# A change to a kernel

A Trainium2 kernel in Tile for eight cores. Each change is traced through the code before it is run; then its result is given, and at the end why.

## The inputs

From the reference program:

~~~python
kernel_name = 'mk_decoder_postln_d1_seqx_r4_5d1401'
~~~

The reference program's inputs, by name, type and shape, before any split over the cores:

~~~text
x: bfloat16 [32, 112, 256]
ctx_1024: bfloat16 [32, 375, 256]
L0_attn_Wq: bfloat16 [256, 256]
L0_attn_bq: bfloat16 [256]
L0_attn_Wk: bfloat16 [256, 256]
L0_attn_bk: bfloat16 [256]
L0_attn_Wv: bfloat16 [256, 256]
L0_attn_bv: bfloat16 [256]
L0_attn_Wo: bfloat16 [256, 256]
L0_attn_bo: bfloat16 [256]
L0_xattn_in_proj_weight: bfloat16 [768, 256]
L0_xattn_in_proj_bias: bfloat16 [768]
L0_xattn_out_proj_weight: bfloat16 [256, 256]
L0_xattn_out_proj_bias: bfloat16 [256]
L0_xattn_lambda_q1: bfloat16 [8]
L0_xattn_lambda_k1: bfloat16 [8]
L0_xattn_lambda_q2: bfloat16 [8]
L0_xattn_lambda_k2: bfloat16 [8]
L0_ffn_gate_w: bfloat16 [8, 256]
L0_ffn_w1: bfloat16 [8, 1024, 256]
L0_ffn_w2: bfloat16 [8, 256, 1024]
L0_ffn_w3: bfloat16 [8, 1024, 256]
~~~

## The kernel

This version passes the check below.

~~~python
import numpy as np
import concourse.bass as bass
import concourse.tile as tile
from concourse import mybir
from concourse.dve_ops import TENSOR_MUL_SAT
BF = mybir.dt.bfloat16
F32 = mybir.dt.float32
ALU = mybir.AluOpType
ACT = mybir.ActivationFunctionType
AX = mybir.AxisListType
NB, T, D, S = 4, 112, 256, 375
NT = NB * T
NS = NB * S
E, F = 8, 1024
EPS = 1e-5
def input_shard_spec():
    m = ("core_a", "core_b", "hbm")
    return {"x": (m, None, None), "ctx_1024": (m, None, None)}
def _const_table():
    t = np.zeros((128, 4 + 2 + 128 + 128), np.float32)
    r = np.arange(128)
    for j in range(4):
        t[:, j] = (r % 32) // 8 == j
    for j in range(2):
        t[:, 4 + j] = (r % 32) // 16 == j
    t[:, 6:134] = np.eye(128)
    t[:, 134:] = np.triu(np.ones((128, 128)), 1)
    return t
def kernel(tc, ins, outs):
    nc = tc.nc
    x, ctx = ins["x"], ins["ctx_1024"]
    out = outs[0]
    V, A, G, PE = nc.vector, nc.scalar, nc.gpsimd, nc.tensor
    with (
        tc.sbuf_pool(name="per", bufs=1) as sp,
        tc.sbuf_pool(name="wk", bufs=2) as wk,
    ):
        at_cm = tc.sbuf_pool(name="at", bufs=1)
        at = at_cm.__enter__()
        def tload(name, src, cols):
            t = at.tile([128, 2, cols], BF, name=name)
            nc.sync.dma_start_transpose(out=t[:], in_=src)
            return t
        xflat = x[:, :, :].flatten_outer_dims()
        cflat = ctx[:, :, :].flatten_outer_dims()
        xT = tload("xT", xflat, NT)
        WqT = tload("WqT", ins["L0_attn_Wq"][:, :], 256)
        WkT = tload("WkT", ins["L0_attn_Wk"][:, :], 256)
        WvT = tload("WvT", ins["L0_attn_Wv"][:, :], 256)
        ipT = tload("ipT", ins["L0_xattn_in_proj_weight"][:, :], 768)
        ctxT = at.tile([128, 2, 1504], BF, name="ctxT")
        nc.sync.dma_start_transpose(out=ctxT[:, :, 0:1488], in_=cflat[0:1488, :])
        WoT = tload("WoT", ins["L0_attn_Wo"][:, :], 256)
        ctail = tload("ctail", cflat[1484:1500, :], 16)
        opT = tload("opT", ins["L0_xattn_out_proj_weight"][:, :], 256)
        def expert(pool, e):
            ts = [pool.tile([128, *sh], BF, name=f"{n}T{e}") for n, sh in (("w1", (2, F)), ("w3", (2, F)), ("w2", (8, D)))]
            for t, n in zip(ts, ("w1", "w3", "w2")):
                nc.sync.dma_start_transpose(out=t[:], in_=ins["L0_ffn_" + n][e, :, :])
            return ts
        wT = [expert(sp, e) for e in range(E - 1)]
        table = nc.inline_tensor(_const_table())
        bcol = sp.tile([128, 4, 2], BF, name="bcol")
        ipb = ins["L0_xattn_in_proj_bias"]
        nc.scalar.dma_start(out=bcol[:, 0], in_=ins["L0_attn_bq"][:].rearrange("(g p) -> p g", p=128))
        nc.scalar.dma_start(out=bcol[:, 1], in_=ins["L0_attn_bk"][:].rearrange("(g p) -> p g", p=128))
        xn = at.tile([T, NB, D], BF, name="xn")
        nc.scalar.dma_start(out=xn[:], in_=x[:, :, :].rearrange("b t d -> t b d"))
        nc.scalar.dma_start(out=bcol[:, 2:4], in_=ipb[0:512].rearrange("(j g p) -> p j g", p=128, j=2))
        brow = sp.tile([128, 4, D], BF, name="brow")
        cmask = sp.tile([128, 6], F32, name="cmask")
        nc.gpsimd.dma_start(out=cmask[:], in_=table[:, 0:6])
        nc.gpsimd.dma_start(out=brow[:, 0], in_=ins["L0_attn_bv"][:].partition_broadcast(128))
        nc.gpsimd.dma_start(out=brow[:, 2], in_=ins["L0_attn_bo"][:].partition_broadcast(128))
        ident = sp.tile([128, 128], BF, name="ident")
        nc.gpsimd.dma_start(out=ident[:], in_=table[:, 6:134])
        nc.gpsimd.dma_start(out=brow[:, 1], in_=ipb[512:768].partition_broadcast(128))
        nc.gpsimd.dma_start(out=brow[:, 3], in_=ins["L0_xattn_out_proj_bias"][:].partition_broadcast(128))
        def fill(ap, v, eng=G):
            eng.memset(ap, v)
        bcf = sp.tile([128, 4, 2], F32, name="bcf")
        V.tensor_copy(bcf[:, 0:2], bcol[:, 0:2])
        V.tensor_copy(bcf[:, 2:4], bcol[:, 2:4])
        bkm = sp.tile([128, 2], F32, name="bkm")
        V.tensor_scalar(out=bkm[:], in0=cmask[:, 4:6], scalar1=bcf[:, 1, 1:2], scalar2=None, op0=ALU.mult)
        Vs = at.tile([T, NB, 16, 17], BF, name="Vs")
        Vc = at.tile([128, NB * 3, 16, 17], BF, name="Vc")
        NE = 6
        ebuf = [at.tile([128, 2 * 448 + 16], BF, name=f"eb{i}") for i in range(NE + 4)]
        qT = at.tile([128, 2, NT + 16], BF, name="qT")
        Kbd = at.tile([128, 2, 2, NT], BF, name="Kbd")
        KcT = at.tile([128, 2, 1504], BF, name="KcT")
        Qbd = at.tile([128, 2, 4, NT], BF, name="Qbd")
        xres = at.tile([T, NB, D], BF, name="xres")
        x1b = at.tile([T, NB, D], BF, name="x1b")
        x1r = at.tile([T, NB, D], BF, name="x1r")
        x1T = at.tile([128, 2, NT], BF, name="x1T")
        x2b = sp.tile([128, NB, D], BF, name="x2b")
        sid = sp.tile([128, NB, E], F32, name="sid")
        x2T = sp.tile([128, 2, NT], BF, name="x2T")
        gT = sp.tile([128, 2, E], BF, name="gT")
        rall = sp.tile([T, NB, 48], F32, name="rall")
        mhalf = sp.tile([T, 1], F32, name="mhalf")
        fill(mhalf[:], -0.5)
        one = sp.tile([T, 1], F32, name="one")
        fill(one[:], 1.0)
        eps = sp.tile([T, 1], F32, name="eps")
        fill(eps[:], EPS)
        fill(qT[:, :, NT:], 0.0)
        for i in range(NE + 4):
            fill(ebuf[i][:, 896:], 0.0)
        fill(Vs[:, :, :, 16:17], 1.0)
        fill(Vc[:, :, :, 16:17], 1.0)
        fill(KcT[:, :, 1500:], 0.0)
        fill(ctxT[:, :, 1500:], 0.0)
        fill(x2b[96:], 0.0)
        fill(sid[96:], 0.0)
        ones = sp.tile([T, 128], BF, name="ones")
        fill(ones[:], 1.0)
        iota = sp.tile([128, 2 * NT], mybir.dt.float16, name="iota")
        G.iota(iota[:], pattern=[[1, 2 * NT]], base=1, channel_multiplier=0, allow_small_or_imprecise_dtypes=True)
        for b in range(NB):
            G.tensor_tensor(out=xres[:, b], in0=xn[:, b], in1=brow[:T, 2], op=ALU.add)
        ectr = [0]
        def next_e():
            t = ebuf[ectr[0] % NE]
            ectr[0] += 1
            return t
        def ln_stats(r):
            st = wk.tile([T, 6], F32, name="st", bufs=4)
            mv = wk.tile([T, 2], F32, name="mv", bufs=4)
            rs = wk.tile([T, 1], F32, name="rs", bufs=4)
            V.bn_stats(out=st[:], in_=r)
            V.bn_aggr(out=mv[:], in_=st[:])
            V.tensor_scalar(out=mv[:, 1:2], in0=mv[:, 1:2], scalar1=EPS, scalar2=None, op0=ALU.add)
            G.tensor_tensor(out=rs[:], in0=mv[:, 1:2], in1=mhalf[:], op=ALU.pow)
            return mv, rs
        def ln(r, ob):
            ln_apply(r, ob, *ln_stats(r))
        def ln_apply(r, ob, mv, rs):
            V.tensor_scalar(out=ob, in0=r, scalar1=mv[:, 0:1], scalar2=rs[:, 0:1], op0=ALU.subtract, op1=ALU.mult)
        with tc.psum_pool(name="ps", bufs=1) as pp:
            edge = [0]
            def ms(shape, dt=F32):
                if edge[0]:
                    return wide(shape, dt)
                return pp.tile(shape, dt, name="x", bufs=2)
            def wide(shape, dt=F32):
                return pp.tile(shape, dt, name="sc", bufs=3)
            def sc():
                return pp.tile([128, 2, 512], F32, name="sc", bufs=3)
            def transpose_tokens(src, dst, al=None):
                pt = (al or ms)([128, 2, T], BF)
                for k in range(2):
                    PE.transpose(pt[:, k, :], src[:, k * 128:(k + 1) * 128], ident[:T, :T])
                V.tensor_copy(dst, pt[:])
            def warm(n):
                p = sc()
                for _ in range(n):
                    PE.matmul(p[:, 0, 0:448], wz[:, 0:128], wz[:], start=True, stop=True)
            wz = at.tile([128, 448], BF, name="wz")
            V.memset(wz[:], 0.0)
            warm(10)
            pq = sc()
            for g in range(2):
                for k in range(2):
                    PE.matmul(pq[:, g, 0:NT], WqT[:, k, g * 128:(g + 1) * 128], xT[:, k, :], start=k == 0, stop=k == 1)
            for g in range(2):
                A.activation(qT[:, g, 0:NT], pq[:, g, 0:NT], ACT.Identity, bias=bcf[:, 0, g:g + 1])
            pk = sc()
            for g in range(2):
                for k in range(2):
                    PE.matmul(pk[:, g, 0:NT], WkT[:, k, g * 128:(g + 1) * 128], xT[:, k, :], start=k == 0, stop=k == 1)
            V.scalar_tensor_tensor(
                out=Kbd[:, 0], in0=pk[:, 0, 0:NT].unsqueeze(1).broadcast_to([128, 2, NT]), scalar=bcf[:, 1, 0:1],
                in1=cmask[:, 4:6].unsqueeze(2).broadcast_to([128, 2, NT]), op0=ALU.add, op1=ALU.mult,
            )
            for i in range(2):
                A.activation(Kbd[:, 1, i], pk[:, 1, 0:NT], ACT.Identity, bias=bkm[:, i:i + 1], scale=cmask[:, 4 + i:5 + i])
            def self_scores(b):
                es = []
                for g in range(2):
                    for h2 in range(2):
                        if (g * 2 + h2) % 2 == 0:
                            e = ebuf[(b * 2 if b < 2 else NE + (b - 2) * 2) + g]
                        p = sc()
                        for q in range(2):
                            rows = slice(64 * h2 + 32 * q, 64 * h2 + 32 * q + 32)
                            PE.matmul(p[:, q, 0:224], qT[rows, g, b * T:b * T + 128], Kbd[rows, g, :, b * T:(b + 1) * T], start=True, stop=True)
                        A.activation(e[:T, h2 * 448:(h2 + 1) * 448].rearrange("p (q n) -> p q n", q=2), p[:T, :, 0:224], ACT.Exp, scale=1.0 / 16)
                    es.append(e)
                return es
            def out_proj(o, w, res, al=None, held=False):
                al = al or ms
                oT = wk.tile([128, 2, T], BF, name="oT", bufs=4)
                transpose_tokens(o, oT[:], al)
                yield 1
                p = al([T, D])
                for k in range(2):
                    PE.matmul(p[:], oT[:, k, :], w[:, k, :], start=k == 0, stop=k == 1 and not held)
                if held:
                    PE.matmul(p[:], ident[:T, :T], res, start=False, stop=True)
                    return p
                r = wk.tile([T, D], F32, name="r", bufs=4)
                V.tensor_tensor(out=r[:], in0=p[:], in1=res, op=ALU.add)
                return r
            def self_av(b, es):
                o = at.tile([T, D], BF, name=f"os{b}")
                av = pp.tile([128, 16, 17], F32, name="x", bufs=2)
                first = True
                for g in range(2):
                    for blk in range(4):
                        for j in range(2):
                            h = g * 8 + blk * 2 + j
                            off = blk * 224 + j * 112
                            PE.matmul(av[:, h], es[g][:T, off:off + 128], Vs[:, b, h, :], start=first, stop=True, skip_group_check=True)
                            first = False
                V.reciprocal(rall[:, b, 32:48], av[:T, :, 16])
                V.tensor_tensor(
                    out=o[:].rearrange("p (h d) -> p h d", d=16), in0=av[:T, :, 0:16],
                    in1=rall[:, b, 32:48].unsqueeze(2).broadcast_to([T, 16, 16]), op=ALU.mult,
                )
                return o
            def self_out(b, o, al=None):
                r = yield from out_proj(o[:], WoT, xres[:, b], al)
                mv, rs = ln_stats(r[:])
                yield -3
                ln_apply(r[:], x1b[:, b], mv, rs)
                yield 1
                transpose_tokens(x1b[:, b], x1T[:, :, b * T:(b + 1) * T], al)
                G.tensor_tensor(out=x1r[:, b], in0=x1b[:, b], in1=brow[:T, 3], op=ALU.add)
                yield 1
                p = (al or ms)([128, 2, T])
                for g in range(2):
                    for k in range(2):
                        PE.matmul(p[:, g], ipT[:, k, g * 128:(g + 1) * 128], x1T[:, k, b * T:(b + 1) * T], start=k == 0, stop=k == 1)
                for g in range(2):
                    V.scalar_tensor_tensor(
                        out=Qbd[:, g, :, b * T:(b + 1) * T],
                        in0=p[:, g].unsqueeze(1).broadcast_to([128, 4, T]), scalar=bcf[:, 2, g:g + 1],
                        in1=cmask[:, 0:4].unsqueeze(2).broadcast_to([128, 4, T]), op0=ALU.add, op1=ALU.mult,
                    )
                yield 1
            def self_v(b2):
                p = sc()
                for i in range(2):
                    b = b2 * 2 + i
                    for k in range(2):
                        PE.matmul(p[:T, i, 0:D], xT[:, k, b * T:(b + 1) * T], WvT[:, k, :], start=k == 0, stop=k == 1)
                for i in range(2):
                    V.tensor_tensor(
                        out=Vs[:, b2 * 2 + i, :, 0:16], in0=p[:T, i, 0:D].rearrange("p (h d) -> p h d", d=16),
                        in1=brow[:T, 0].rearrange("p (h d) -> p h d", d=16), op=ALU.add,
                    )
            def ctx_keys(j):
                p = sc()
                for g in range(2):
                    for k in range(2):
                        PE.matmul(p[:, g, 0:500], ipT[:, k, 256 + g * 128:256 + (g + 1) * 128], ctxT[:, k, j * 500:(j + 1) * 500], start=k == 0, stop=k == 1)
                for g in range(2):
                    A.activation(KcT[:, g, j * 500:(j + 1) * 500], p[:, g, 0:500], ACT.Identity, bias=bcf[:, 3, g:g + 1])
            def ctx_values(u):
                p = sc()
                for i in range(2):
                    for k in range(2):
                        PE.matmul(p[:, i, 0:D], ctxT[:, k, (u + i) * 125:(u + i) * 125 + 128], ipT[:, k, 512:768], start=k == 0, stop=k == 1)
                V.tensor_tensor(
                    out=Vc[:, u:u + 2, :, 0:16], in0=p[:, :, 0:D].rearrange("p i (h d) -> p i h d", d=16),
                    in1=brow[:, 1].rearrange("p (h d) -> p h d", d=16).unsqueeze(1).broadcast_to([128, 2, 16, 16]), op=ALU.add,
                )
            def run(gen):
                for _ in gen:
                    pass
            def keys_late(j, g):
                p = ms([128, 500])
                for k in range(2):
                    PE.matmul(p[:], ipT[:, k, 256 + g * 128:256 + (g + 1) * 128], ctxT[:, k, j * 500:(j + 1) * 500], start=k == 0, stop=k == 1)
                V.tensor_scalar(out=KcT[:, g, j * 500:(j + 1) * 500], in0=p[:], scalar1=bcf[:, 3, g:g + 1], scalar2=None, op0=ALU.add)
            def values_late(u):
                p = ms([128, D])
                for k in range(2):
                    PE.matmul(p[:], ctxT[:, k, u * 125:u * 125 + 128], ipT[:, k, 512:768], start=k == 0, stop=k == 1)
                V.tensor_tensor(
                    out=Vc[:, u, :, 0:16], in0=p[:].rearrange("p (h d) -> p h d", d=16),
                    in1=brow[:, 1].rearrange("p (h d) -> p h d", d=16), op=ALU.add,
                )
            es = [self_scores(0)]
            self_v(0)
            os_ = [self_av(0, es[0])]
            run(self_out(0, os_[0]))
            es += [self_scores(1)]
            V.tensor_copy(ctxT[:, :, 1488:1500], ctail[:, :, 4:16])
            ctx_keys(0)
            es += [self_scores(2)]
            ctx_values(0)
            ctx_keys(1)
            os_ += [self_av(1, es[1])]
            es += [self_scores(3)]
            ctx_values(2)
            ctx_values(4)
            self_v(1)
            gn = sp.tile([E, D], BF, name="gn")
            nc.gpsimd.dma_start(out=gn[:], in_=ins["L0_ffn_gate_w"][:, :])
            lamv = sp.tile([128, 4, 8], BF, name="lamv")
            for i, n in enumerate(("q1", "k1", "q2", "k2")):
                nc.gpsimd.dma_start(out=lamv[:, i], in_=ins["L0_xattn_lambda_" + n][:].partition_broadcast(128))
            tri = sp.tile([128, 128], BF, name="tri")
            nc.gpsimd.dma_start(out=tri[:], in_=table[:, 134:])
            lp = sp.tile([128, 2, 8], F32, name="lp")
            ls = sp.tile([128, 2], F32, name="ls")
            cf = sp.tile([128, 2], F32, name="cf")
            lv = lamv[:].rearrange("p (a b) c -> p a b c", b=2)
            V.tensor_tensor(out=lp[:], in0=lv[:, :, 0], in1=lv[:, :, 1], op=ALU.mult)
            V.tensor_reduce(out=ls[:], in_=lp[:], axis=AX.X, op=ALU.add)
            A.activation(ls[:], ls[:], ACT.Exp)
            G.memset(cf[:, 0:1], 0.8)
            V.scalar_tensor_tensor(out=cf[:, 1:2], in0=ls[:, 1:2], scalar=-0.2, in1=ls[:, 0:1], op0=ALU.add, op1=ALU.subtract)
            V.tensor_scalar(out=cf[:, 1:2], in0=cf[:, 1:2], scalar1=0.8, scalar2=None, op0=ALU.mult)
            pg = ms([128, 2, E], BF)
            for k in range(2):
                PE.transpose(pg[:, k, :], gn[:, k * 128:(k + 1) * 128], ident[:E, :E])
            V.tensor_copy(gT[:], pg[:])
            M = sp.tile([T, NB, E], BF, name="M")
            R = route_tiles(sp)
            Pe = sp.tile([128, E, 2, NT], BF, name="P")
            Pl = {0: wk.tile([128, 2, NT], BF, name="Pl")}
            def P(e, b):
                return Pe[:, e, b] if b < 2 else Pl[e][:, b - 2]
            dummy = sp.tile([T, 1], F32, name="dummy")
            io8 = sp.tile([T, 2, E], mybir.dt.uint32, name="io8")
            G.iota(io8[:], pattern=[[0, 2], [1, E]], base=0, channel_multiplier=0)
            def scores(b, g, c, h2):
                p = sc()
                for q in range(2):
                    blk = h2 * 2 + q
                    rows = slice(32 * blk, 32 * blk + 32)
                    PE.matmul(p[:, q, 0:448], KcT[rows, g, b * S + c * 125:b * S + c * 125 + 128], Qbd[rows, g, :, b * T:(b + 1) * T], start=True, stop=True)
                return p
            def exps(p):
                e = next_e()
                A.activation(e[:125, 0:896].rearrange("p (q n) -> p q n", q=2), p[:125, :, 0:448], ACT.Exp, scale=8.0 ** -0.5)
                return e
            avs, ob = {}, {}
            def values(e, b, g, c, h2):
                if c == 0 and h2 == 0:
                    avs[b, g] = pp.tile([128, 16, 17], F32, name="x", bufs=2)
                av = avs[b, g]
                for q in range(2):
                    for j in range(4):
                        h = (h2 * 2 + q) * 2 + j // 2
                        off = q * 448 + j * 112
                        PE.matmul(av[:, h * 2 + j % 2], e[:125, off:off + 128], Vc[:125, b * 3 + c, g * 8 + h, :], start=c == 0 and h2 == 0 and q == 0 and j == 0, stop=c == 2, skip_group_check=True)
                if c == 2 and h2 == 1:
                    norm(b, g, av)
            def norm(b, g, av):
                if g == 0:
                    ob[b] = wk.tile([T, D], BF, name="o")
                rr = rall[:, b, g * 16:(g + 1) * 16]
                rc = wk.tile([T, 8, 2], F32, name="rc")
                t = wk.tile([T, 16, 17], F32, name="t")
                V.tensor_copy(t[:], av[:T])
                V.reciprocal(rr, t[:, :, 16])
                V.tensor_tensor(out=rc[:], in0=rr.rearrange("p (h s) -> p h s", s=2), in1=cf[:T].unsqueeze(1).broadcast_to([T, 8, 2]), op=ALU.mult)
                t0 = t[:, :, 0:16]
                V.tensor_tensor(out=t0, in0=t0, in1=rc[:].rearrange("p h s -> p (h s)").unsqueeze(2).broadcast_to([T, 16, 16]), op=ALU.mult)
                t2 = t0.rearrange("p (h s) d -> p h s d", s=2)
                V.tensor_tensor(out=ob[b][:, g * 128:(g + 1) * 128].rearrange("p (h d) -> p h d", d=16), in0=t2[:, :, 1], in1=t2[:, :, 0], op=ALU.add)
            def cross_out(b, al=None):
                al = al or ms
                last = b == NB - 1
                yield 0 if last else 3
                r = yield from out_proj(ob[b][:], opT, x1r[:, b], al, last)
                mv, rs = ln_stats(r[:])
                yield -3
                ln_apply(r[:], x2b[:T, b], mv, rs)
                yield 1
                transpose_tokens(x2b[:T, b], x2T[:, :, b * T:(b + 1) * T], al)
                yield 1
                gs = al([T, E])
                for k in range(2):
                    PE.matmul(gs[:], x2T[:, k, b * T:(b + 1) * T], gT[:, k, :], start=k == 0, stop=k == 1)
                route_top(nc, R, b, gs, io8, M[:, b])
                yield 2
                rk = al([T, E])
                PE.matmul(rk[:], tri[:T, :T], M[:, b], start=True, stop=b == 0)
                for bb in range(b):
                    PE.matmul(rk[:], ones[:, :T], M[:, bb], start=False, stop=bb == b - 1)
                if last:
                    counts(al)
                V.scalar_tensor_tensor(out=sid[:T, b], in0=rk[:], scalar=1.0, in1=M[:, b], op0=ALU.add, op1=ALU.mult)
                yield 0
                if last:
                    V.tensor_scalar(out=cnt[:], in0=cp[0][:], scalar1=1.0, scalar2=None, op0=ALU.max)
                    for bb in (2, 3):
                        select(V, 0, bb)
                    V.tensor_copy(pf[0][:, 1:], cp[0][:])
                V.tensor_scalar(out=R["rk"][:, b], in0=rk[:], scalar1=1.0, scalar2=None, op0=ALU.add)
                if b < 2:
                    for e in range(E):
                        if e % 2 == 0:
                            yield -1
                        select(V, e, b)
            def select(eng, e, b):
                eng.tensor_scalar(out=P(e, b), in0=iota[:, 0:NT], scalar1=sid[:, b, e:e + 1], scalar2=None, op0=ALU.is_equal)
            cnt = sp.tile([128, E], mybir.dt.int32, name="cnt")
            pf = [sp.tile([128, E + 1], F32, name=f"pf{i}") for i in range(4)]
            for t in pf:
                G.memset(t[:, 0:1], 0.0)
            cp = []
            def counts(al):
                cp.append(al([128, E]))
                for b in range(NB):
                    PE.matmul(cp[0][:], ones[:], M[:, b], start=b == 0, stop=b == NB - 1)
            units = [(b, g, c, h2) for b in range(NB) for g in range(2) for c in range(3) for h2 in range(2)]
            n = len(units)
            chains = []
            eng = mybir.EngineType
            with tc.manual_schedule(engines={eng.PE, eng.Activation, eng.DVE, eng.Pool}):
                es_, done = [], 0
                now = [0]
                def tick():
                    now[0] += 1
                    busy = False
                    for ch in list(chains):
                        if ch[1] <= now[0] and (ch[2] or not busy):
                            busy = busy or not ch[2]
                            lag = next(ch[0], None)
                            if lag is None:
                                chains.remove(ch)
                            else:
                                ch[1:] = [now[0] + abs(lag), lag < 0]
                def start(gen):
                    chains.append([gen, now[0], False])
                def av_upto(last):
                    nonlocal done
                    while done <= last and done < n:
                        u = units[done]
                        values(es_[done], *u)
                        done += 1
                        if done % 12 == 0 and done < n:
                            start(cross_out(u[0]))
                def queries(b):
                    o = self_av(b, es[b])
                    yield 2
                    yield from self_out(b, o)
                def context():
                    for g in range(2):
                        keys_late(2, g)
                        yield 1
                    for u in range(6, 12):
                        values_late(u)
                        yield 1
                start(self_out(1, os_[1]))
                start(queries(2))
                start(context())
                start(queries(3))
                for p in range(0, n, 2):
                    ps = [scores(*units[p]), scores(*units[p + 1])]
                    tick()
                    edge[0] = 0
                    es_ += [exps(q) for q in ps]
                    av_upto(p - 2)
                    edge[0] = done > 0 and done % 6 == 0
                    tick()
                edge[0] = 0
                A.activation(dummy[:], mhalf[:], ACT.Silu)
                av_upto(n)
                last = cross_out(NB - 1, wide)
                while True:
                    more = next(last, None) is not None
                    for ch in list(chains):
                        if next(ch[0], None) is None:
                            chains.remove(ch)
                    if not more and not chains:
                        break
        at_cm.__exit__(None, None, None)
        late_cm = tc.sbuf_pool(name="late", bufs=1)
        late = late_cm.__enter__()
        mine = late.tile([T, NB, D], BF, name="mine")
        with tc.psum_pool(name="ps2", bufs=1) as pp:
            def sh(eng, i, dims):
                r = eng.shape_register(i)
                eng.move_shape([r], [dims])
                return r
            pr, ar, vr = {}, {}, {}
            def regs(e):
                for eng, d in ((V, vr), (PE, pr), (A, ar)):
                    d[e] = sh(eng, e, [(1, eng.value_load(cnt[0:1, e:e + 1]))])
            yc = late.tile([128, 2, 3 * NT], BF, name="yc")
            yt = [late.tile([128, 2, 512], BF, name=f"yt{i}") for i in range(2)]
            PwT = late.tile([128, 7, NT + 16], BF, name="PwT")
            wT.append(expert(late, E - 1))
            every = late.tile([T, NB, 8, D], BF, name="every")
            Pw = late.tile([T, NB, 2, 2 * NT], BF, name="Pw")
            ysm = late.tile([128, 7, D], BF, name="ysm")
            off = sp.tile([128, E + 1], mybir.dt.int32, name="off")
            slot = sp.tile([T, NB, 2], F32, name="slot")
            cs = sp.tile([T, NB, E], F32, name="cs")
            z8 = sp.tile([T, NB, 2, E], F32, name="z8")
            xs = {}
            def dispatch(e, k):
                if k == 0:
                    xs[e] = late.tile([128, 2, 512], BF, name="xs", bufs=2)
                xg = pp.tile([128, 512], F32, name="xg", bufs=1)
                for b in range(NB):
                    PE.matmul(xg[:, 0:NT].shape_from_register(pr[e]), x2b[:, b, k * 128:(k + 1) * 128], P(e, b).shape_from_register(pr[e]), start=b == 0, stop=b == NB - 1)
                if k == 0 or e > 0:
                    A.activation(xs[e][:, k, 0:NT].shape_from_register(ar[e]), xg[:, 0:NT].shape_from_register(ar[e]), ACT.Copy)
                else:
                    V.tensor_copy(xs[e][:, k, 0:NT].shape_from_register(vr[e]), xg[:, 0:NT].shape_from_register(vr[e]))
            def prefix():
                for i, d in enumerate((1, 2, 4)):
                    G.tensor_copy(pf[i + 1][:, 0:d], pf[i][:, 0:d])
                    G.tensor_tensor(out=pf[i + 1][:, d:], in0=pf[i][:, d:], in1=pf[i][:, :E + 1 - d], op=ALU.add)
                G.tensor_copy(off[:], pf[3][:])
                G.tensor_tensor(out=cs[:], in0=R["rk"][:], in1=pf[3][:T, 0:E].unsqueeze(1).broadcast_to([T, NB, E]), op=ALU.add)
                G.tensor_tensor(out=z8[:], in0=R["oh"][:], in1=cs[:].unsqueeze(2).broadcast_to([T, NB, 2, E]), op=ALU.mult)
            def weights(b, i):
                V.tensor_scalar(out=Pw[:, b, i], in0=iota[:T, :], scalar1=slot[:, b, i:i + 1], scalar2=R["rz"][:, b, i:i + 1], op0=ALU.is_equal, op1=ALU.mult)
                if i == 1:
                    G.tensor_tensor(out=Pw[:, b, 0], in0=Pw[:, b, 0], in1=Pw[:, b, 1], op=ALU.add)
            def weights_t(w):
                pt = pp.tile([128, NT], BF, name="xg", bufs=1)
                for b in range(NB):
                    PE.transpose(pt[:, b * T:(b + 1) * T], Pw[:, b, 0, w * 128:(w + 1) * 128], ident[:T, :T])
                A.activation(PwT[:, w, 0:NT], pt[:], ACT.Copy)
            def second(e, f, h, y):
                for d in range(2):
                    PE.matmul(y[d][:].shape_from_register(pr[e]), wT[e][2][:, f, d * 128:(d + 1) * 128], h[:].shape_from_register(pr[e]), start=f == 0, stop=f == 7)
                if f == 7:
                    t = yt[e % 2]
                    A.activation(t[:, 0, 0:NT].shape_from_register(ar[e]), y[0][:].shape_from_register(ar[e]), ACT.Copy)
                    if e == E - 1:
                        V.tensor_copy(t[:, 1, 0:NT].shape_from_register(vr[e]), y[1][:].shape_from_register(vr[e]))
                    else:
                        A.activation(t[:, 1, 0:NT].shape_from_register(ar[e]), y[1][:].shape_from_register(ar[e]), ACT.Copy)
                    o = G.value_load(off[0:1, e:e + 1], min_val=0, max_val=2 * NT)
                    G.tensor_copy(yc[:, :, bass.ds(o, NT)], t[:, :, 0:NT])
            windows = {(4, 6): 0, (5, 0): 1, (5, 6): 2, (6, 0): 3, (6, 6): 4, (7, 0): 5, (7, 3): 6}
            eng = mybir.EngineType
            with tc.manual_schedule(engines={eng.PE, eng.Activation, eng.DVE, eng.Pool}):
                regs(0)
                dispatch(0, 0)
                dispatch(0, 1)
                prefix()
                for t in yt:
                    G.memset(t[:], 0.0)
                G.memset(PwT[:, :, NT:], 0.0)
                rw = route_weights(nc, R)
                regs(1)
                pend, step, hold = [], 0, 0
                for e in range(E):
                    y = [pp.tile([128, NT], F32, name=f"y{d}", bufs=1) for d in range(2)]
                    for f in range(8):
                        step += 1
                        fs = slice(f * 128, (f + 1) * 128)
                        h1 = pp.tile([128, NT], F32, name="h1", bufs=2)
                        h3 = pp.tile([128, NT], F32, name="h3", bufs=3)
                        for hh, w in ((h1, wT[e][0]), (h3, wT[e][1])):
                            for k in range(2):
                                PE.matmul(hh[:].shape_from_register(pr[e]), w[:, k, fs], xs[e][:, k, 0:NT].shape_from_register(pr[e]), start=k == 0, stop=k == 1)
                        s = late.tile([128, NT], BF, name="s", bufs=3)
                        A.activation(s[:].shape_from_register(ar[e]), h1[:].shape_from_register(ar[e]), ACT.Silu)
                        h = late.tile([128, NT], BF, name="h", bufs=7)
                        V.custom_op(TENSOR_MUL_SAT, out=h[:].shape_from_register(vr[e]), in0=s[:].shape_from_register(vr[e]), in1=h3[:].shape_from_register(vr[e]), s0=3.3e38, s1=-3.3e38)
                        pend.append((e, f, h, y))
                        for _ in range(2):
                            if len(pend) > 3 and (pend[0][1] > 0 or step >= hold):
                                if pend[0][1] == 7:
                                    hold = step + 2
                                second(*pend.pop(0))
                        if e + 1 < E:
                            if f == 0:
                                Pl[e + 1] = wk.tile([128, 2, NT], BF, name="Pl")
                                for b in (2, 3):
                                    V.tensor_scalar(out=P(e + 1, b).shape_from_register(vr[e + 1]), in0=iota[:, 0:NT].shape_from_register(vr[e + 1]), scalar1=sid[:, b, e + 1:e + 2], scalar2=None, op0=ALU.is_equal)
                            if f in (2, 4):
                                dispatch(e + 1, f // 2 - 1)
                        if e == 0:
                            next(rw, None)
                        if f == 5 and e + 2 < E:
                            regs(e + 2)
                        if (e, f) == (0, 5):
                            V.tensor_reduce(out=slot[:], in_=z8[:], axis=AX.X, op=ALU.add)
                        if f == 6 and e < NB:
                            weights(e, 0)
                        if f == 1 and 0 < e <= NB:
                            weights(e - 1, 1)
                        if (e, f) in windows:
                            weights_t(windows[e, f])
                for q in pend:
                    second(*q)
                for i in range(5):
                    warm = pp.tile([128, NT], F32, name="xg", bufs=1)
                    PE.matmul(warm[:], ident[:], PwT[:, i, 0:NT], start=True, stop=True)
                for w in range(7):
                    pt = pp.tile([128, D], BF, name=("h1", "h3")[w % 2], bufs=2 + w % 2)
                    for d in range(2):
                        PE.transpose(pt[:, d * 128:(d + 1) * 128], yc[:, d, w * 128:(w + 1) * 128], ident[:])
                    (V.tensor_copy if w % 2 else A.copy)(ysm[:, w], pt[:])
                A.activation(dummy[:], mhalf[:], ACT.Sqrt, bias=one[:])
                ps = {}
                for b in range(NB):
                    p = ps[b] = pp.tile([128, D], F32, name=("h1", "h3")[b % 2], bufs=2 + b % 2)
                    for w in range(7):
                        PE.matmul(p[:], PwT[:, w, b * T:b * T + 128], ysm[:, w], start=w == 0, stop=False)
                    PE.matmul(p[:T], ident[:T, :T], x2b[:T, b], start=False, stop=True)
                st = [wk.tile([T, 6], F32, name=f"fs{b}") for b in range(NB)]
                mv = [wk.tile([T, 2], F32, name=f"fm{b}") for b in range(NB)]
                sd = [wk.tile([T, 1], F32, name=f"fd{b}") for b in range(NB)]
                def stats(b):
                    V.bn_stats(out=st[b][:], in_=ps[b][:T])
                    V.bn_aggr(out=mv[b][:], in_=st[b][:])
                    A.activation(sd[b][:], mv[b][:, 1:2], ACT.Sqrt, bias=eps[:])
                def final(b):
                    V.reciprocal(sd[b][:], sd[b][:])
                    ln_apply(ps[b][:T], mine[:, b], mv[b], sd[b])
                stats(0)
                for b in range(NB):
                    if b + 1 < NB:
                        stats(b + 1)
                    final(b)
            with tc.collective(replica_groups=[list(range(8))], shared_outs=[every[:, b] for b in range(NB)], sems=NB) as cc:
                for b in range(NB):
                    cc.remote_dma_broadcast_einops(every[:, b], mine[:, b], remote_sem=cc.sems[b], repeat="R p f -> S p R f")
                for b in range(NB):
                    cc.wait_inc(cc.sems[b], 16, acquire=[every[:, b]])
                    (nc.sync if b % 2 == 0 else nc.scalar).dma_start(out=out[:, :, :].rearrange("(r b) t d -> b t r d", r=8)[b], in_=every[:, b])
        late_cm.__exit__(None, None, None)
def route_tiles(sp):
    t = lambda n, *sh: sp.tile([T, NB, *sh], F32, name=f"r{n}")
    r = dict(s=t("s", E), ng=t("ng", E), m=t("m", 8), oh=t("oh", 2, E), fac=t("fac", 2, E), d=t("d", 2, E),
             keep=t("keep", 2, E), ex=t("ex", 2, E), z=t("z", 2), rz=t("rz", 2), rk=t("rk", E))
    r["ix"] = sp.tile([T, NB, 8], mybir.dt.uint32, name="rix")
    return r
def route_top(nc, r, b, gs, io8, M):
    V = nc.vector
    oh = r["oh"][:, b]
    V.max(out=r["m"][:, b], in_=gs[:])
    V.max_index(out=r["ix"][:, b], in_max=r["m"][:, b], in_values=gs[:])
    V.tensor_tensor(out=oh, in0=io8[:], in1=r["ix"][:, b, 0:2].unsqueeze(2).broadcast_to([T, 2, E]), op=ALU.is_equal)
    V.tensor_tensor(out=M, in0=oh[:, 0], in1=oh[:, 1], op=ALU.add)
    V.tensor_copy(r["s"][:, b], gs[:])
def route_weights(nc, r):
    V, A = nc.vector, nc.scalar
    s, d, fac, keep, ex, oh = r["s"], r["d"], r["fac"], r["keep"], r["ex"], r["oh"]
    mb = r["m"][:, :, 0:2].unsqueeze(3).broadcast_to([T, NB, 2, E])
    V.scalar_tensor_tensor(out=r["ng"][:], in0=s[:], scalar=-1.0, in1=s[:], op0=ALU.mult, op1=ALU.max)
    V.tensor_tensor(out=d[:], in0=mb, in1=s[:].unsqueeze(2).broadcast_to([T, NB, 2, E]), op=ALU.subtract)
    V.tensor_tensor(out=fac[:], in0=mb, in1=r["ng"][:].unsqueeze(2).broadcast_to([T, NB, 2, E]), op=ALU.max)
    yield
    V.scalar_tensor_tensor(out=keep[:], in0=fac[:], scalar=0.02, in1=d[:], op0=ALU.mult, op1=ALU.is_ge)
    V.tensor_scalar(out=d[:], in0=d[:], scalar1=0.0, scalar2=None, op0=ALU.max)
    V.tensor_tensor(out=keep[:, :, 1], in0=keep[:, :, 1], in1=oh[:, :, 0], op=ALU.subtract)
    yield
    A.activation(ex[:], d[:], ACT.Tanh, scale=0.5)
    yield
    V.tensor_scalar(out=d[:], in0=ex[:], scalar1=1.0, scalar2=None, op0=ALU.add)
    V.tensor_scalar(out=ex[:], in0=ex[:], scalar1=-1.0, scalar2=1.0, op0=ALU.mult, op1=ALU.add)
    V.reciprocal(d[:], d[:])
    V.tensor_tensor(out=ex[:], in0=ex[:], in1=keep[:], op=ALU.mult)
    yield
    V.tensor_tensor(out=ex[:], in0=ex[:], in1=d[:], op=ALU.mult)
    V.tensor_reduce(out=r["z"][:], in_=ex[:], axis=AX.X, op=ALU.add)
    yield
    V.reciprocal(r["rz"][:], r["z"][:])
~~~

## The check

Each version is built for the chip and then run in the instruction-level simulator with its race detector on. The run must end, and the outputs must be finite and agree with the reference within bounds. A version can fail by a data race, a semaphore race, a deadlock, NaN or inf, wrong values, a read of memory that it has not written, or a refusal by the build. The simulator fills memory that was never written with NaN and refuses most reads of bytes that still belong to an earlier tile. Tile gives a tile its slot at its first write; tiles of one tag take their slots in the order in which the code first writes them, while other ready work may be reordered; a deadlock over slots is found when the kernel is built. The race detector takes semaphore waits and drains, with what follows from them, as order. Queue order serves between TensorE's matmuls and transposes, except in the row-tile case below; on another engine it does not order a compute instruction's write after an earlier compute instruction's read, whatever the distance. It also counts as data races, when nothing orders them, two engines on one PSUM bank and 32-partition quadrant, reads included; two matmuls from different row tiles of one tiling mode into one bank and quadrant; and two Pool instructions in which different Q7 cores both read or both write the same 16 partitions, the cores being counted from each operand's start partition. A wait on an engine's compute instruction covers its earlier compute instructions. Most reads of SBUF or PSUM bytes last written under another tensor's name are refused, padding included.

## Change 1, to the kernel above

~~~diff
--- before.py
+++ after.py
@@ -88,7 +88,7 @@
         NE = 6
         ebuf = [at.tile([128, 2 * 448 + 16], BF, name=f"eb{i}") for i in range(NE + 4)]
         qT = at.tile([128, 2, NT + 16], BF, name="qT")
-        Kbd = at.tile([128, 2, 2, NT], BF, name="Kbd")
+        Kbd = [at.tile([128, 2, NT], BF, name=f"Kbd{g}") for g in range(2)]
         KcT = at.tile([128, 2, 1504], BF, name="KcT")
         Qbd = at.tile([128, 2, 4, NT], BF, name="Qbd")
         xres = at.tile([T, NB, D], BF, name="xres")
@@ -160,23 +160,24 @@
                     PE.matmul(p[:, 0, 0:448], wz[:, 0:128], wz[:], start=True, stop=True)
             wz = at.tile([128, 448], BF, name="wz")
             V.memset(wz[:], 0.0)
-            warm(10)
+            warm(8)
             pq = sc()
             for g in range(2):
                 for k in range(2):
                     PE.matmul(pq[:, g, 0:NT], WqT[:, k, g * 128:(g + 1) * 128], xT[:, k, :], start=k == 0, stop=k == 1)
             for g in range(2):
                 A.activation(qT[:, g, 0:NT], pq[:, g, 0:NT], ACT.Identity, bias=bcf[:, 0, g:g + 1])
-            pk = sc()
+            pk = [ms([128, NT]) for _ in range(2)]
             for g in range(2):
                 for k in range(2):
-                    PE.matmul(pk[:, g, 0:NT], WkT[:, k, g * 128:(g + 1) * 128], xT[:, k, :], start=k == 0, stop=k == 1)
+                    PE.matmul(pk[g][:], WkT[:, k, g * 128:(g + 1) * 128], xT[:, k, :], start=k == 0, stop=k == 1)
             V.scalar_tensor_tensor(
-                out=Kbd[:, 0], in0=pk[:, 0, 0:NT].unsqueeze(1).broadcast_to([128, 2, NT]), scalar=bcf[:, 1, 0:1],
+                out=Kbd[0][:], in0=pk[0][:].unsqueeze(1).broadcast_to([128, 2, NT]), scalar=bcf[:, 1, 0:1],
                 in1=cmask[:, 4:6].unsqueeze(2).broadcast_to([128, 2, NT]), op0=ALU.add, op1=ALU.mult,
             )
             for i in range(2):
-                A.activation(Kbd[:, 1, i], pk[:, 1, 0:NT], ACT.Identity, bias=bkm[:, i:i + 1], scale=cmask[:, 4 + i:5 + i])
+                A.activation(Kbd[1][:, i], pk[1][:], ACT.Identity, bias=bkm[:, i:i + 1], scale=cmask[:, 4 + i:5 + i])
+            warm(6)
             def self_scores(b):
                 es = []
                 for g in range(2):
@@ -186,7 +187,7 @@
                         p = sc()
                         for q in range(2):
                             rows = slice(64 * h2 + 32 * q, 64 * h2 + 32 * q + 32)
-                            PE.matmul(p[:, q, 0:224], qT[rows, g, b * T:b * T + 128], Kbd[rows, g, :, b * T:(b + 1) * T], start=True, stop=True)
+                            PE.matmul(p[:, q, 0:224], qT[rows, g, b * T:b * T + 128], Kbd[g][rows, :, b * T:(b + 1) * T], start=True, stop=True)
                         A.activation(e[:T, h2 * 448:(h2 + 1) * 448].rearrange("p (q n) -> p q n", q=2), p[:T, :, 0:224], ACT.Exp, scale=1.0 / 16)
                     es.append(e)
                 return es
@@ -194,7 +195,7 @@
                 al = al or ms
                 oT = wk.tile([128, 2, T], BF, name="oT", bufs=4)
                 transpose_tokens(o, oT[:], al)
-                yield 1
+                yield 2
                 p = al([T, D])
                 for k in range(2):
                     PE.matmul(p[:], oT[:, k, :], w[:, k, :], start=k == 0, stop=k == 1 and not held)
@@ -226,10 +227,10 @@
                 mv, rs = ln_stats(r[:])
                 yield -3
                 ln_apply(r[:], x1b[:, b], mv, rs)
-                yield 1
+                yield 2
                 transpose_tokens(x1b[:, b], x1T[:, :, b * T:(b + 1) * T], al)
                 G.tensor_tensor(out=x1r[:, b], in0=x1b[:, b], in1=brow[:T, 3], op=ALU.add)
-                yield 1
+                yield 2
                 p = (al or ms)([128, 2, T])
                 for g in range(2):
                     for k in range(2):
@@ -240,7 +241,7 @@
                         in0=p[:, g].unsqueeze(1).broadcast_to([128, 4, T]), scalar=bcf[:, 2, g:g + 1],
                         in1=cmask[:, 0:4].unsqueeze(2).broadcast_to([128, 4, T]), op0=ALU.add, op1=ALU.mult,
                     )
-                yield 1
+                yield 2
             def self_v(b2):
                 p = sc()
                 for i in range(2):
@@ -289,16 +290,12 @@
             os_ = [self_av(0, es[0])]
             run(self_out(0, os_[0]))
             es += [self_scores(1)]
-            V.tensor_copy(ctxT[:, :, 1488:1500], ctail[:, :, 4:16])
             ctx_keys(0)
             es += [self_scores(2)]
             ctx_values(0)
             ctx_keys(1)
             os_ += [self_av(1, es[1])]
             es += [self_scores(3)]
-            ctx_values(2)
-            ctx_values(4)
-            self_v(1)
             gn = sp.tile([E, D], BF, name="gn")
             nc.gpsimd.dma_start(out=gn[:], in_=ins["L0_ffn_gate_w"][:, :])
             lamv = sp.tile([128, 4, 8], BF, name="lamv")
@@ -373,9 +370,9 @@
                 mv, rs = ln_stats(r[:])
                 yield -3
                 ln_apply(r[:], x2b[:T, b], mv, rs)
-                yield 1
+                yield 2
                 transpose_tokens(x2b[:T, b], x2T[:, :, b * T:(b + 1) * T], al)
-                yield 1
+                yield 2
                 gs = al([T, E])
                 for k in range(2):
                     PE.matmul(gs[:], x2T[:, k, b * T:(b + 1) * T], gT[:, k, :], start=k == 0, stop=k == 1)
@@ -420,10 +417,11 @@
                 now = [0]
                 def tick():
                     now[0] += 1
-                    busy = False
+                    busy = 0
+                    most = 2 if now[0] <= 24 else 1
                     for ch in list(chains):
-                        if ch[1] <= now[0] and (ch[2] or not busy):
-                            busy = busy or not ch[2]
+                        if ch[1] <= now[0] and (ch[2] or busy < most):
+                            busy += not ch[2]
                             lag = next(ch[0], None)
                             if lag is None:
                                 chains.remove(ch)
@@ -440,21 +438,31 @@
                         if done % 12 == 0 and done < n:
                             start(cross_out(u[0]))
                 def queries(b):
+                    if b == 2:
+                        self_v(1)
+                        yield 2
                     o = self_av(b, es[b])
                     yield 2
                     yield from self_out(b, o)
                 def context():
-                    for g in range(2):
-                        keys_late(2, g)
-                        yield 1
-                    for u in range(6, 12):
+                    for u in range(2, 12):
+                        if u == 6:
+                            for g in range(2):
+                                keys_late(2, g)
+                                yield 2
                         values_late(u)
-                        yield 1
+                        yield 2
+                V.tensor_copy(ctxT[:, :, 1488:1500], ctail[:, :, 4:16])
                 start(self_out(1, os_[1]))
+                start(context())
                 start(queries(2))
-                start(context())
+                asked = {2: chains[-1]}
                 start(queries(3))
+                asked[3] = chains[-1]
                 for p in range(0, n, 2):
+                    if p in (24, 36):
+                        while asked[p // 12] in chains:
+                            tick()
                     ps = [scores(*units[p]), scores(*units[p + 1])]
                     tick()
                     edge[0] = 0
~~~

### Trace

1. The hunks in order.
- `Kbd` becomes two SBUF tiles `Kbd0`, `Kbd1` of [128, 2, NT], with the same total bytes.
- `warm(10)` becomes `warm(8)`. `pk` moves from one "sc" tile to two `ms([128, NT])` tiles of PSUM tag "x". `warm(6)` is added on "sc".
- The `self_scores` operand becomes `Kbd[g][rows, :, ...]`.
- `yield 1` becomes `yield 2` in `out_proj`, `self_out` and `cross_out`.
- The `ctail` copy, `ctx_values(2)`, `ctx_values(4)` and `self_v(1)` leave the straight part. They return as a copy before the first `start`, as `context()` with u = 2..11, and as the first step of `queries(2)`.
- `tick()` lets two ordinary chains step while `now[0] <= 24`.
- `context` starts before the queries, and loops on `asked` guard p = 24 and p = 36.

2. Shapes and banks. `pk[g]` is 448 fp32 = 1792 B, one bank. Tag "x" holds 2 one-bank slots (`av` is 1088 B, `keys_late` 2000 B), and "sc" holds 3 two-bank slots: 8 banks, as before. `edge[0]` is 0 there, so `ms` takes "x". `Kbd[0][:]` is [128, 2, 448] against the broadcast of `pk[0]`; `Kbd[1][:, i]` is [128, 448]; the matmul operand is [32, 2, 112], writing 224 columns. The DVE instruction has one PSUM tensor input, as the Trainium skill's PSUM page requires. All columns of both tiles are written before `self_scores(0)`.

3. Does `warm(6)` clash with a later tile in its slot? Nobody reads its tile, and a score tile may follow it there. A warm matmul spans all 128 rows while a score matmul uses 32 rows, so they are not two row tiles of one tiling mode. The TensorE page states that matmuls start and complete in program order. The slot frees on PE's own completion, so nothing cycles. Closed, with slight residual risk.

4. The chain order decides whether readers are traced after writers. List: S1 = `self_out(1)`, C = `context`, Q2, Q3. Each p gives two ticks, so p = 0..22 uses ticks 1..24.
- Tick 1: S1 transposes (next 3); C writes Vc[2] (next 3). Two steps taken, so Q2 and Q3 wait.
- Tick 2: Q2 runs `self_v(1)` (next 4), then Q3 runs `self_av(3)` (next 4).
- Tick 3: S1 projects (priority at 6); C writes Vc[3].
- Tick 4: Q2 runs `self_av(2)`; Q3 transposes.
- Tick 5: C writes Vc[4].
- Tick 6: S1 `ln_apply`; Q2 transposes; Q3 projects (priority at 9).
- Tick 7: C writes Vc[5].
- Tick 8: S1 transposes; Q2 projects (priority at 11).
- Tick 9: C `keys_late(2, 0)`; Q3 `ln_apply`.
- Tick 10: S1 writes Qbd for b = 1.
- Tick 11: C `keys_late(2, 1)`; Q2 `ln_apply`; Q3 transposes.
- Tick 12: S1 ends.
- Tick 13: C writes Vc[6]; Q2 transposes; Q3 is held back.
- Tick 14: Q3 writes Qbd for b = 3.
- Tick 15: C writes Vc[7]; Q2 writes Qbd for b = 2.
- Ticks 16 and 17: Q3, then Q2, end. C writes Vc[8], [9], [10], [11] at 17, 19, 21, 23.

5. Is `Vs[:, 3]` unwritten when `self_av(3)` reads it? Both fall in tick 2, but the list puts Q2 first, so `self_v(1)` is traced earlier and the dependency exists. This closes narrowly: had Q3 been stepped first, the read would have met unwritten memory.

6. Are the other moved writes in time?
- Scores of b = 1 start at p = 12, after ticks 1..12; Qbd came at tick 10. Scores of b = 2 and 3 come at p = 24 and 36, long after ticks 15 and 14.
- `values` of unit 4 reads Vc[2] at p = 6; it was written at tick 1. Units 12, 14 and 16 read Vc[3..5] from p = 14; they were written by tick 7. Unit 24 reads Vc[6] at p = 26; C finished its values at tick 23.
- KcT columns from 1000 are first touched by c = 1 of b = 2 (875..1002), unit 26, p = 26; keys came at ticks 9 and 11.
- ctxT 1488..1499 is needed by `keys_late` and u = 11. The copy precedes every `start`, and the fill covers 1500..1503. `ctx_keys(0)` and `(1)` stop at 1000 and `ctx_values(0)` at 253.

7. Do two chains per tick exhaust the two "x" slots while one `avs` tile is held? Every step except the `rk` step allocates its tile and traces its last reader before yielding, so the next writer waits only for earlier instructions. At an `av` change, `norm` traces its copy out of the old tile before the new tile's first matmul. `edge` does not help: from p = 2 the count after `av_upto(p - 2)` is p − 1, odd, so `done % 6 == 0` is false, and at p = 0 `done > 0` is false. Only `rk` needs following.

8. `rk` is held over `yield 0`; its last reader is `R["rk"]`. Could another chain allocate "x" between them, giving a cycle on PE and DVE?
- `cross_out(0)` starts after tick 15 and first steps at 16 (next 19). It transposes at 19, projects at 21, applies at 24, transposes at 26, does `gs` at 28, `rk` at 30, and reads `rk` at 31. `context` ended at tick 25, so cross 0 heads the list, and `most` is 1. Cross 1, first stepped at 29, next steps at 32.
- Cross 1 transposes at 32, projects at 34, applies at 37, transposes at 39, does `gs` at 41, `rk` at 43, and reads at 44. Cross 2, due at 43, is blocked by `busy` at both ticks. Between them `av_upto(40)` does units 39 and 40, with no new `av`.
- Cross 2 transposes at 45 and projects at 47; the loop ends at tick 48.

No allocation comes between, so no cycle forms.

9. The tail. Cross 2 still has `ln_apply`, transpose, `gs`, `rk` and the read, one per round, on "x" with all `av` tiles finished. `last` uses "sc". Cross 2 writes M[2] in round 3 and sid[2] in round 4; `last` forms `rk` and counts in round 7. Its `select` of b = 2, 3 follows in round 8. `cp` and `rk` hold two of three "sc" slots.

10. Other buffers. "sc": `self_v(1)` falls in tick 2, after the exps of p = 0, and needs one slot. `oT`, `r`, `mv` and `rs` (bufs 4) never have more than three live holders. Tag "o": ob[2] is written at p = 32, after ob[0] was read at tick 19; ob[3] at p = 44, after ob[1] was read at tick 32. ebuf 6..9 stay apart from the six rotating buffers. The `asked` lists are mutated in place, and their chains are already removed, so the guards end at once.

11. Weighing. No reader precedes its writer, and no slot wait reaches a later instruction. The riskiest new access is `self_av(3)` reading `Vs[:, 3]` in the tick that writes it; `start(queries(2))` before `start(queries(3))` closes it. The unread `warm(6)` tile is the remaining doubt. The forecast is a pass.

Verdict before the run: it passes the check (chance of passing: 89 in 100).

### Result

The version passed the check.

## Why change 1 passed

A near version read memory that it had not written, or went out of bounds:

~~~text
concourse.bass_interp.WorkerFailure: Worker process crashed during simulation: 1 (exit code 1), 2 (exit code 1), 3 (exit code 1), 4 (exit code 1), 5 (exit code 1), 6 (exit code 1), 7 (exit code 1), 8 (exit code 1)
Worker 1 raised RuntimeError: Attempt to read data for sbuf tensor Qbd_200 (id: 59) accessed memory that's uninitialized
(The other workers' errors are in this exception's `raised`, and on stderr.)
~~~

From that version to this one:

~~~diff
--- before.py
+++ after.py
@@ -418,8 +418,9 @@
                 def tick():
                     now[0] += 1
-                    busy = False
+                    busy = 0
+                    most = 2 if now[0] <= 24 else 1
                     for ch in list(chains):
-                        if ch[1] <= now[0] and (ch[2] or not busy):
-                            busy = busy or not ch[2]
+                        if ch[1] <= now[0] and (ch[2] or busy < most):
+                            busy += not ch[2]
                             lag = next(ch[0], None)
                             if lag is None:
@@ -453,9 +454,14 @@
                         yield 2
                 V.tensor_copy(ctxT[:, :, 1488:1500], ctail[:, :, 4:16])
+                start(self_out(1, os_[1]))
                 start(context())
-                start(self_out(1, os_[1]))
                 start(queries(2))
+                asked = {2: chains[-1]}
                 start(queries(3))
+                asked[3] = chains[-1]
                 for p in range(0, n, 2):
+                    if p in (24, 36):
+                        while asked[p // 12] in chains:
+                            tick()
                     ps = [scores(*units[p]), scores(*units[p + 1])]
                     tick()
~~~

The riskiest point is the read of `Qbd` by `scores`. The `Qbd` columns of batch 2 are written only in the seventh step of chain `queries(2)`, the fifth of its `self_out`, after `self_v(1)` and `self_av`, and the main loop reads them from p = 24, after 24 ticks. A chain that lags leaves them unwritten when the code issues the read.

In the near version `context()` came first and `busy` let one ordinary chain step per tick. `context()` returns every 2 ticks, so it took every odd tick to 25 and left the even ones. `self_out(1)` used 2, 4, 10, 12 and 14, writing batch 1 at 12, just before p = 12. `queries(2)` used 6, 8, 16 and 18, stepped by priority at 21, and transposed at 24. Its `Qbd` write would fall at 26, after the read. The message names `Qbd_200` but no region; by these ticks batch 2 is the first that is read before its write.

Now `most = 2 if now[0] <= 24 else 1` lets a query chain step beside `context()`, and `Qbd` is written at ticks 10, 15 and 14 for batches 1, 2 and 3. Behind that, `while asked[p // 12] in chains: tick()` would force both query chains to finish; here they already have, so it runs no tick. The deciding rule, that memory is written before it is read, is the check's and the message's.

On a chip. No chip run of this version is shown, and a pass in the simulator leaves that open.

The trace in hindsight. The forecast was right. Steps 4 and 6 decided it: the hand-run ticks put the `Qbd` writes at 10, 15 and 14, against reads from p = 12, 24 and 36. Recounted from the code, the ticks, the `cross_out` times and the unit indices agree. Step 11 ranked `self_av(3)` on `Vs[:, 3]` as riskiest; the near run failed at `Qbd`, which step 6 had closed for this version with two ticks to spare for batch 1, while `Vs[:, 3]` rests on list order within one tick. The pass settles, for the simulator, the doubt over the unread `warm(6)` tile in step 3 and over the "x" slots in steps 7 and 8. Step 5's remark on stepping Q3 first was not run.

To carry over. When work moves into chains that share a limited number of steps per tick, run the ticks by hand for every producer and compare its last write with the loop trip that first reads it; a chain listed first that returns every second tick can starve the others.
